# A change to a kernel

A Trainium2 kernel in raw Bass. Each change is traced through the code before it is run; then its result is given, and at the end why.

## The inputs

From the reference program:

~~~python
kernel_name = 'mk_conv_preact_d2_conv_nchw256_r2_e0f8a0'
~~~

The reference program's inputs, by name, type and shape:

~~~text
x: float32 [4, 128, 32, 32]
L0_conv_w_off: float32 [27, 128, 3, 3]
L0_conv_b_off: float32 [27]
L0_conv_weight: float32 [128, 128, 3, 3]
L0_conv_bias: float32 [128]
L0_conv_gamma: float32 [128]
L0_conv_beta: float32 [128]
L1_conv_w1: float32 [128, 128, 3, 3]
L1_conv_gamma1: float32 [128]
L1_conv_beta1: float32 [128]
L1_conv_w2: float32 [128, 128, 3, 3]
L1_conv_gamma2: float32 [128]
L1_conv_beta2: float32 [128]
~~~

## The kernel

This version passes the check below. Parts that the changes do not touch are left out, as marked.

~~~python
from contextlib import ExitStack
import concourse.bass as bass
from concourse import mybir
F32 = mybir.dt.float32
F32R = mybir.dt.float32r
I32 = mybir.dt.int32
ALU = mybir.AluOpType
ACT = mybir.ActivationFunctionType
AX = mybir.AxisListType
B, C, H, W = 4, 128, 32, 32
P = 128
K = 3
TAPS = K * K
HW = H * W
OFFC = 3 * TAPS
GRP = 32
EPS = 1e-5
BIG = 512
# ... lines 19 to 22 left out
HALF = W // 2
COL0 = (0, W - WC)
PAIRS = (H + K - 1) // 2
CH = (PAIRS + 1) // 2
CHUNKS = B * CH
# ... lines 28 to 34 stand in the diff
SPECULATED = 3
RING = 2
ROWS = H + 2
PW = W + 2
TR = P // W
NT = HW // P
TILES = B * NT
def build(nc, x, w_off, b_off, wd, bias, gamma, beta, w1, g1, be1, w2, g2, be2, out):
# ... lines 43 to 47 left out
    with ExitStack() as ctx:
        def sb(name, shape, dt=F32, of=None):
            return (of or ctx).enter_context(nc.sbuf_tensor(name, shape, dt))
        def sem(name):
            return ctx.enter_context(nc.semaphore(name))
        GN0, GN8, GN1, BN1, BN2 = range(5)
        xs = sb("xs", [P, B, HW])
        xb = sb("xb", [P, B, HW])
        xhi = sb("xhi", [P, RING * ROWS, PW], F32R)
        xlo = sb("xlo", [P, RING * ROWS, PW], F32R)
        wraw = [sb(f"wraw{i}", [P, C * TAPS]) for i in range(2)]
        wdhi = sb("wdhi", [P, TAPS, P], F32R)
        wdlo = sb("wdlo", [P, TAPS, P], F32R)
        q1 = sb("q1", [P, TAPS, P], F32R)
# ... lines 62 to 68 stand in the diff
        xtt = sb("xtt", [P, 2, NT, 2, P], F32R)
        patch = sb("patch", [KW, PATCHES, 4, 2, P], F32R)
        zpad = sb("zpad", [K * W, 2 * P])
        ident = sb("ident", [P, P])
# ... lines 73 to 79 stand in the diff
        ci = sb("ci", [P, 4], I32)
        cf = sb("cf", [P, 4])
        coli = sb("coli", [P, K * WC], I32)
        rowi = sb("rowi", [P, WR], I32)
# ... lines 84 to 90 stand in the diff
        st = sb("st", [P, 5, 2 * B, 6])
        mv = sb("mv", [P, 5, B, 2])
# ... lines 93 to 95 left out
        with ExitStack() as own:
            shi = sb("shi", [KW, 2, TAPS * P], F32R, own)
            slo = sb("slo", [KW, 2, TAPS * P], F32R, own)
            vhi = sb("vhi", [P, VSLOTS, TAPS, W], F32R, own)
            vlo = sb("vlo", [P, VSLOTS, TAPS, W], F32R, own)
# ... lines 101 to 110 stand in the diff
            zany = sb("zany", [P, HW], F32, own)
            xwin = sb("xwin", [P, 2, 2, TR, W], F32R, own)
            xnt = sb("xnt", [P, HW], F32, own)
            cols = [sb(f"cols{m}", [P, NT * TR, W], F32, own) for m in range(2)]
            rows = [sb(f"rows{m}", [P, NT * TR, NT], F32, own) for m in range(2)]
            vany = sb("vany", [P, 2, 4, P], F32, own)
            sany = sb("sany", [P, 2, 4, P], F32, own)
            bxf = sb("bxf", [P, TAPS], F32, own)
            byf = sb("byf", [P, NT, TAPS * TR], F32, own)
            colf = sb("colf", [P, W], F32, own)
# ... lines 121 to 127 stand in the diff
        O_PS = PS[:, 7, 0:WROWS * W]
        Q_PS = PS[:, 2, P:P + K * P]
        FZ_PS = [PS[:, m, 0:P] for m in range(2)]
        FO_PS = [PS[:, 2 + m, 0:P] for m in range(2)]
        x_half = [sem(f"x_half{h}") for h in range(2)]
        x_in = [sem(f"x_in{b}") for b in range(B)]
        woff_in, wd_in, w1_in, w2_in, vec_in, boff_in = (
            sem(n) for n in ("woff_in", "wd_in", "w1_in", "w2_in", "vec_in", "boff_in"))
        gps, consts, dch, pads, zeroed, tabs, tab_ok = (
            sem(n) for n in ("gps", "consts", "dch", "pads", "zeroed", "tabs", "tab_ok"))
# ... lines 138 to 143 left out
        woff_t, woff_hi, woff_ok = sem("woff_t"), sem("woff_hi"), sem("woff_ok")
        wd_t, wd_hi, wd_ok = sem("wd_t"), sem("wd_hi"), sem("wd_ok")
        off_mm, off_tail, off_sum, off_t = (sem(n) for n in ("off_mm", "off_tail", "off_sum", "off_t"))
        rep_in = [sem(f"rep_in{b}") for b in range(B)]
        mask_ok, far_in, far_t, far_ok = (sem(n) for n in ("mask_ok", "far_in", "far_t", "far_ok"))
# ... lines 149 to 156 left out
        f_om, f_pos, f_xn, f_xl, f_xw, f_zmm, f_z, f_v, f_s, f_mm, f_y, f_any = (
            sem(n) for n in ("f_om", "f_pos", "f_xn", "f_xl", "f_xw", "f_zmm", "f_z", "f_v", "f_s", "f_mm", "f_y", "f_any"))
# ... lines 159 to 171 left out
        def group_sums(n, b):
            at = images(n, b)
# ... lines 174 to 207 left out
        def taps_at(n, u):
            s = 4 * (n % CH) + 2 * u
            return (K, TAPS) if s == 0 else (0, 2 * K) if s == H else (0, TAPS)
        def weights_at(m, n, part):
            v = m.rearrange("k (t p) -> k t p", p=P)
# ... lines 213 to 220 stand in the diff
        def hat_cols(n):
            return hat[:, n % HATS, TAPS * WR:HAT]
        def v_parts(n, u):
            s = 4 * (n % CH) + 2 * u
# ... lines 225 to 230 left out
            else:
                slot = s % 16
# ... lines 233 to 237 left out
        TAP_ORDER = [[K + 1] + [k for k in range(TAPS) if k != K + 1], [k for k in range(TAPS) if k != K + 1] + [K + 1]]
        def tap_rows(h, k):
            return (1 if (h, k // K) == (0, 0) else 0), H // 2 - (1 if (h, k // K) == (1, K - 1) else 0)
        def tap_out(m, h, k):
            r0, r1 = tap_rows(h, k)
            return square(m)[:, r0:r1, :]
        def tap_in(img, b, h, k):
            r0, r1 = tap_rows(h, k)
            r = b % RING * ROWS + h * (H // 2) + k // K
            return img[:, r + r0:r + r1, k % K:k % K + W]
        PARTS = ((0, 4), (4, TAPS))
        PIECES = ((8, 7), (6, 5, 4), (3, 2), (1, 0))
        def piece_at(n, place):
            m = 2 * n + place - 5
            b, r = m // (2 * CH), m % (2 * CH)
# ... lines 253 to 255 left out
            return p[0:2] if p and p[2] == len(PIECES) - 1 else None
        PIECES_SPECULATED = sum(piece_at(n, place) is not None for n in range(SPECULATED) for place in range(2))
# ... lines 258 to 263 stand in the diff
            for h in range(2):
                sp.dma_start(chunk(xs, h), chunk(x_v, h)).then_inc(x_half[h], 16)
            for b in range(1, B):
                sp.dma_start(xs[:, b, :], x_v[:, b, :]).then_inc(x_in[b], 16)
            sp.dma_start(wraw[0][:, :], w1.rearrange(flat)).then_inc(w1_in, 16)
# ... lines 269 to 275 stand in the diff
            def store_pixels(b):
# ... lines 277 to 289 stand in the diff
                    sp.wait_ge(xt_out[b], 16)
                if n >= PATCHES:
                    sp.wait_ge(v_mm, pairs_through(n - PATCHES))
                    sp.wait_ge(patch_in[n % PATCHES], patches_through(n - PATCHES))
                for m in range(2 * pairs(n)):
# ... lines 295 to 308 stand in the diff
            replicate(2)
            replicate(3)
            for n in range(PATCHES, CHUNKS):
                fetch_patches(n)
            for n in range(CHUNKS - PATCHES, CHUNKS):
                sp.wait_ge(patch_in[n % PATCHES], patches_through(n))
            for n in range(2 * B):
                if n not in ACT_STORES:
                    sp.wait_ge(out_ok[n], 1)
                    sp.dma_start(chunk(out_v, n), ychunk(n)).then_inc(out_done, 16)
            sp.wait_ge(out_done, 16 * 2 * B)
        @block.gpsimd
        def _(pool):
            g = nc.gpsimd
            g.memset(ident[:, :], 1.0).then_inc(gps, 1)
# ... lines 324 to 337 left out
            for img in (xhi, xlo):
                m = img[:, :, :].bitcast(F32)
                by_image = m.rearrange("p (b r) w -> p b r w", b=RING)
                for border in (by_image[:, :, 0, :], by_image[:, :, ROWS - 1, :], by_image[:, :, 1:ROWS - 1, 0:PW:PW - 1]):
                    g.memset(border, 0.0).then_inc(pads, 1)
# ... lines 343 to 349 stand in the diff
            g.iota(colw[:, :], [[1, W]], base=0, channel_multiplier=0).then_inc(consts, 1)
            g.iota(byi[:, :], [[TR, NT], [1, K], [0, K], [1, TR]], base=-1, channel_multiplier=0).then_inc(consts, 1)
            for i, arrived in enumerate((w1_in, w2_in)):
                pool.wait_ge(arrived, 16)
                n = C * TAPS
                for level in range(FOLDS):
                    src = wraw[i] if level == 0 else fold[i]
                    n //= 2
                    g.tensor_tensor(fold[i][:, 0:n], src[:, 0:n], src[:, n:2 * n], ALU.add).then_inc(tern_fold, 1)
                    pool.wait_ge(tern_fold, FOLDS * i + level + 1)
            def distances(n):
# ... lines 361 to 367 stand in the diff
                                om_at(n, 0).unsqueeze(3).to_broadcast([P, K, K, WR]),
                                rtab[:, :].unsqueeze(1).unsqueeze(1).to_broadcast([P, K, K, WR]), ALU.subtract).then_inc(hat_d, 1)
                g.tensor_tensor(hat_cols(n).rearrange("p (y x j) -> p y x j", y=K, x=K),
                                om_at(n, TAPS).unsqueeze(3).to_broadcast([P, K, K, WC]),
                                ctab[:, :, :].unsqueeze(1).to_broadcast([P, K, K, WC]), ALU.subtract).then_inc(hat_d, 1)
# ... lines 373 to 401 left out
        def _(pe):
# ... lines 403 to 406 left out
            for k in range(TAPS):
                last = t.transpose(PS[:, 0, k * OFFC:(k + 1) * OFFC], v[:, k, :], ident[0:OFFC, 0:OFFC])
            last.then_inc(woff_t, 1)
            def turn_deformable(m):
# ... lines 411 to 413 left out
                for k in range(K * m, K * m + K):
                    last = t.transpose(PS[:, 1 + m, (k % K) * P:(k % K + 1) * P], v[:, k, :], ident[:, :])
                last.then_inc(wd_t, 1)
            def group_mean(n, b):
# ... lines 418 to 420 left out
            def group_square(n, b):
# ... lines 422 to 428 left out
            def turn_image(b):
# ... lines 430 to 434 left out
                for k in range(NT):
                    last = t.transpose(T_PS[b % 2][:, k, :], plain(b)[:, k * P:(k + 1) * P], ident[:, :])
                last.then_inc(xt_mm, 1)
            def offset_part(b, h, part):
                if (b, h, part) == (0, 0, 0):
                    pe.wait_ge(xhi_top, 1)
                elif not part:
                    pe.wait_ge(xhi_ok, b + 1)
                else:
                    pe.wait_ge(xlo_ok, b + 1)
                if (b, h) == (1, 1):
# ... lines 446 to 460 stand in the diff
            pe.wait_ge(woff_ok, 1)
            pe.wait_ge(pads, 6)
            for part in range(2):
                for h in range(2):
# ... lines 465 to 476 stand in the diff
                    pe.wait_ge(slo_ok, 2 * n - 1 + part)
                else:
                    pe.wait_ge(xtlo_ok, B)
                m = P if pairs(n) == 2 else P // 2
                for tap in range(PARTS[part][0], min(PARTS[part][1], taps_at(n, pairs(n) - 1)[1])):
                    last = t.transpose(S_PS[:, tap * P:tap * P + m], vt[0:m, n % 2, tap, :], ident[0:m, 0:m])
                last.then_inc(s_mm, 1)
            def sample(n, u):
# ... lines 485 to 491 left out
                elif n == 0:
                    pe.wait_ge(off_sum, 2 * B)
                hi, lo = (m[:, n % 2, :].rearrange("k (t q w) -> k q t w", t=TAPS, q=4) for m in (shi, slo))
                t0, t1 = taps_at(n, u)
                for e in range(2):
                    m = 2 * u + e
                    at = (slice(None), slice(2 * u, 2 * u + 2), slice(t0, t1), slice(e * HALF, (e + 1) * HALF))
# ... lines 499 to 501 left out
                    last = t.matmul(v, patch[:, n % PATCHES, m, 1, :], hi[at], start=False, stop=True)
                last.then_inc(v_mm, 1)
            def combine(b, k, piece):
                if piece == 0:
                    pe.wait_ge(vlo_ok, pair_no(CH * b + 2 * k + 1, 1) + 1)
                    if (b, k) != (0, 0):
                        pe.wait_ge(y_ok, WGRPS * b + k)
                if piece == 1:
                    pe.wait_ge(vlo_ok, pair_no(CH * b + 2 * k + 2, 0) + 1)
                for tap in PIECES[piece]:
                    ky, kx = K - 1 - tap // K, tap % K
                    s = (WROWS * k + ky) % 16
                    hi, lo = (m[:, s:s + WROWS, tap, :] for m in (vhi, vlo))
                    w = K * ky + kx
                    t.matmul(O_PS, wdhi[:, w, :], hi, start=(tap == TAPS - 1), stop=False)
                    t.matmul(O_PS, wdhi[:, w, :], lo, start=False, stop=False)
                    last = t.matmul(O_PS, wdlo[:, w, :], hi, start=False, stop=(tap == 0))
# ... lines 519 to 525 stand in the diff
                    t.transpose(Q_PS[0:6, 0:P], tw[:, 0:6], ident[:, :]).then_inc(tern_tr, 1)
                else:
                    pe.wait_ge(tern_rd, 1)
                    t.matmul(Q_PS[:, P:P + 12], ones[0:6, :], tw[0:6, 8:20], start=True, stop=True).then_inc(tern_bc, 1)
            def turn_ternary(i):
# ... lines 531 to 534 left out
                for k in range(K):
                    last = t.transpose(Q_PS[:, k * P:(k + 1) * P], v[:, i % K * K + k, :], ident[:, :])
                last.then_inc(q_t, 1)
# ... lines 538 to 559 left out
            def slot(n):
                if n >= 0:
                    sample(n, 0)
                if piece_at(n, 0):
                    combine(*piece_at(n, 0))
                if n >= 0:
                    sample(n, 1)
                used = None
                if n >= 0 and n + 1 < CHUNKS:
                    pe.wait_ge(slo_ok, 2 * n + 4)
                    used = beside(n)
                if n + 2 < CHUNKS:
                    turn_weights_out(n + 2, 0)
                if piece_at(n, 1):
                    combine(*piece_at(n, 1))
                if n + 2 < CHUNKS:
                    if used:
                        pe.wait_ge(*used)
                    turn_weights_out(n + 2, 1)
            def conv_part(q, b, h, part, done):
                src, ready = ((xhi, xhi_ok), (xlo, xlo_ok))[part] if done is c1_mm else ((xhi, r1hi_ok), (xlo, r1lo_ok))[part]
                pe.wait_ge(ready, B + b + 1 if done is c1_mm else 2 * b + h + 1 + (h == 0))
                for i, k in enumerate(TAP_ORDER[part]):
                    last = t.matmul(tap_out(PS[:, 2 * b + h, :], h, k), q[:, k, :], tap_in(src, b, h, k),
                                    start=(i == 0 and part == 0), stop=(i == TAPS - 1 and part == 1))
                if part:
                    last.then_inc(done, 1)
            def convolutions():
# ... lines 588 to 597 left out
                        for sums, n, i in between.get((b, m - 1 if b == 0 else m), ()):
                            sums(n, i)
# ... lines 600 to 609 stand in the diff
            near = pe.value_load(fari[0:1, 0:1], min_val=0, max_val=1)
            with pe.If(near == 1):
                for n in range(SPECULATED, CHUNKS):
                    slot(n)
# ... lines 614 to 619 left out
            with pe.Else():
# ... lines 621 to 627 left out
                for b in range(B):
                    with pe.Fori(0, TAPS) as k:
# ... lines 630 to 638 left out
                        for pt in range(NT):
                            pe.wait_ge(f_z, (it + 1) * NT + 2)
                            pe.wait_ge(f_y, it * NT + pt + 1)
                            for j in range(NT):
                                if j % 4 == 0:
                                    pe.wait_ge(f_s, (it * NT + pt) * 2 + j // 4 + 1)
                                last = t.matmul(FO_PS[pt % 2], zany[:, j * P:(j + 1) * P], sany[:, j // 4, j % 4, :],
                                                start=(j == 0), stop=(j == NT - 1))
                            last.then_inc(f_mm, 1)
# ... lines 648 to 656 left out
                for part in range(2):
                    conv_part(q1, 0, 0, part, c1_mm)
                convolutions()
        @block.scalar
        def _(act):
            a = nc.scalar
# ... lines 663 to 674 stand in the diff
                    a.activation(nsm[:, n, 3, images(n, b)], nsm[:, n, 2, images(n, b)], ACT.Sqrt).then_inc(gn_std, 1)
                    return
# ... lines 677 to 682 left out
                a.activation(nsm[:, n, 3, images(n, b)], var, ACT.Sqrt, bias=eps[:, 0:1]).then_inc(gn_std, 1)
            def heads(n, b):
                act.wait_ge(gn_ok, order(n, b) + 1)
                if b >= RING:
                    act.wait_ge(off_mm if n == GN0 else c1_mm, 2 * (b - RING) + 2)
                parts = ((0, H // 2 + 1, xhi_top), (H // 2 + 1, H, xhi_ok)) if (n, b) == (GN0, 0) else ((0, H, xhi_ok),)
                for r0, r1, done in parts:
                    a.activation(inner(xhi, b)[:, r0:r1, :], square(xs[:, b, :])[:, r0:r1, :], ACT.Identity,
                                 bias=shift_of(n, b), scale=scale_of(n, b)).then_inc(done, 1)
            def whole(n, b):
                a.activation(plain(b), xs[:, b, :], ACT.Identity, bias=shift_of(n, b),
                             scale=scale_of(n, b)).then_inc(xn_ok, 1)
            def normalise_y(b):
                act.wait_ge(gn_ok, order(GN8, b) + 1)
                a.activation(plain(b), plain(b), ACT.Identity, bias=shift_of(GN8, b),
# ... lines 698 to 714 stand in the diff
                act.wait_ge(hat_d, 2 * n + 2)
                a.activation(v, v, ACT.Abs).then_inc(hat_a, 1)
                act.wait_ge(hat_a, n + 1)
                a.activation(v, v, ACT.Relu, scale=-1.0, bias=1.0).then_inc(hat_ok, 1)
            def weights_hi(n, part):
                act.wait_ge(s_mm, 2 * n + part + 1)
                if n >= 2:
                    act.wait_ge(v_mm, pairs_through(n - 2))
                a.activation(weights_at(shi[:, n % 2, :], n, part), weights_at(S_PS[:, 0:TAPS * P], n, part),
                             ACT.Copy).then_inc(shi_ok, 1)
            def sampled_hi(n, u):
# ... lines 726 to 728 left out
                for src, places in v_parts(n, u):
                    last = a.activation(places(vhi), src, ACT.Copy)
                last.then_inc(vhi_ok, 1)
# ... lines 732 to 759 left out
            def slot(n):
                if n >= 0:
                    sampled_hi(n, 0)
                if n + 4 < CHUNKS:
                    hats(n + 4)
                if ends_in(n):
                    output(*ends_in(n))
                if n in TURNS:
                    copy_weights(TURNS.index(n))
                if n >= 0:
                    sampled_hi(n, 1)
                if n + 2 < CHUNKS:
                    weights_hi(n + 2, 0)
                    weights_hi(n + 2, 1)
                beside(n)
            def finish():
# ... lines 776 to 785 left out
                for n, hi in [(1, 1), (0, 1), (1, 0)] + [(n, hi) for n in range(2, 2 * B) for hi in (1, 0)]:
# ... lines 787 to 790 left out
                    dst, src, done = ((chunk(r1, n), PS[:, n, :], r1_ok), (chunk_rows(xhi, n), square(PS[:, n, :]), r1hi_ok))[hi]
                    a.activation(dst, src, ACT.Relu, bias=shift_of(BN1, 0), scale=scale_of(BN1, 0)).then_inc(done, 1)
                root(BN2, 0)
                act.wait_ge(gn_ok, order(BN2, 0) + 1)
                for n in range(2 * B):
                    act.wait_ge(f_scaled, n + 1)
                    a.activation(ychunk(n), ychunk(n), ACT.Relu, bias=shift_of(BN2, 0)).then_inc(f_relu, 1)
# ... lines 798 to 804 left out
            for m in range(K):
                act.wait_ge(wd_t, m + 1)
                a.activation(wdhi[:, K * m:K * m + K, :], PS[:, 1 + m, 0:K * P].rearrange("p (k o) -> p k o", k=K),
                             ACT.Copy).then_inc(wd_hi, 1)
            heads(GN0, 1)
# ... lines 810 to 837 stand in the diff
                slot(n)
            act.wait_ge(far_ok, 1)
            near = act.value_load(fari[0:1, 0:1], min_val=0, max_val=1)
            with act.If(near == 1):
                for n in range(SPECULATED, CHUNKS):
                    slot(n)
# ... lines 844 to 847 left out
            with act.Else():
# ... lines 849 to 852 left out
                act.wait_ge(shi_ok, 2 * SPECULATED + 4)
# ... lines 854 to 861 stand in the diff
                    a.activation(inner(xhi, 0), square(xs[:, b, :]), ACT.Identity, bias=shift_of(GN0, b),
                                 scale=scale_of(GN0, b)).then_inc(f_xn, 1)
                    a.activation(xnt[:, :], xs[:, b, :], ACT.Identity, bias=shift_of(GN0, b),
                                 scale=scale_of(GN0, b)).then_inc(f_xn, 1)
                    with act.Fori(0, TAPS) as k:
                        it = b * TAPS + k
                        for j in range(NT):
                            act.wait_ge(f_zmm, it * NT + j + 1)
                            act.wait_ge(f_mm, it * NT)
                            a.activation(zany[:, j * P:(j + 1) * P], FZ_PS[j % 2], ACT.Copy).then_inc(f_z, 1)
# ... lines 872 to 886 left out
        def _(dve):
            d = nc.vector
            steps = [0]
            def link(ins):
                steps[0] += 1
                ins.then_inc(dch, 1)
# ... lines 893 to 899 stand in the diff
            def square_plus(out, a_, c_, scratch):
                if a_.shape[-1] == 1:
                    return d.scalar_tensor_tensor(out=out, in0=a_, scalar=a_, in1=c_, op0=ALU.mult, op1=ALU.add)
                link(d.tensor_tensor(scratch, a_, a_, ALU.mult))
                return d.tensor_tensor(out, scratch, c_, ALU.add)
# ... lines 905 to 910 left out
            def variance(n, b):
                s = small(n, b)
                if n in (BN1, BN2):
                    dve.wait_ge(gn_in, order(n, b) + 1)
                    d.tensor_scalar(s[4], mv[:, n, 0:1, 0], -1.0, None, ALU.mult)
                    d.tensor_scalar(s[7], mv[:, n, 0:1, 1], EPS, -0.5, ALU.add, ALU.mult).then_inc(gn_var, 1)
# ... lines 917 to 942 left out
            def half_stats(n, b, h):
                src = xs[:, b, :] if n != GN8 else plain(b)
                return d.bn_stats(st[:, n, 2 * b + h, :], src[:, h * BIG:(h + 1) * BIG])
            def image_stats(n, b, last=True, halves=(0, 1)):
                for h in halves:
                    if (n, b) == (GN0, 0):
                        dve.wait_ge(x_half[h], 16)
                    ins = half_stats(n, b, h)
                link(ins)
                ins = d.bn_aggr(mv[:, n, b, :], st[:, n, 2 * b:2 * b + 2, :])
# ... lines 953 to 957 left out
            def tails(n, b):
                dve.wait_ge(xn_ok, (B if n == GN1 else 0) + b + 1)
                d.tensor_tensor(inner(xlo, b), square(plain(b)), inner(xhi, b), ALU.subtract).then_inc(xlo_ok, 1)
# ... lines 961 to 998 left out
            def ternary(i):
                dve.wait_ge(tern_b, i + 1)
                d.scalar_tensor_tensor(out=wraw[i][:, :], in0=wraw[i][:, :], scalar=tw[:, 32 + i:33 + i], in1=wscr[:, :],
                                       op0=ALU.is_gt, op1=ALU.subtract).then_inc(tern_ok, 1)
            def tern_step(step):
                if step < 4:
                    weights_extreme(step)
                elif step == 4:
                    weights_sums()
                elif step == 5:
                    weights_reduce()
                elif step == 6:
                    weights_thresholds()
# ... lines 1012 to 1026 stand in the diff
                d.tensor_tensor(weights_at(slo[:, n % 2, :], n, part), weights_at(S_PS[:, 0:TAPS * P], n, part),
                                weights_at(shi[:, n % 2, :], n, part), ALU.subtract).then_inc(slo_ok, 1)
            def sampled_lo(n, u):
# ... lines 1030 to 1032 left out
                for src, places in v_parts(n, u):
                    last = d.tensor_tensor(places(vlo), src, places(vhi), ALU.subtract)
                last.then_inc(vlo_ok, 1)
# ... lines 1036 to 1066 left out
            def slot(n):
                if n >= 0:
                    sampled_lo(n, 0)
                    sums_read(n)
                    sampled_lo(n, 1)
                if n + 2 < CHUNKS:
                    weights_lo(n + 2, 0)
                    weights_lo(n + 2, 1)
                beside(n)
            def finish():
# ... lines 1077 to 1093 left out
                def conv_stats(n, done):
                    for m in range(2 * B):
                        dve.wait_ge(done, m + 1)
                        ins = d.bn_stats(st[:, n, m, :], PS[:, m, :])
# ... lines 1098 to 1103 left out
                d.tensor_scalar(chunk(r1, 0), PS[:, 0, :], scale_of(BN1, 0), shift_of(BN1, 0), ALU.mult, ALU.add).then_inc(r1_first, 1)
                dve.wait_ge(r1_first, 1)
                d.tensor_scalar(chunk(r1, 0), chunk(r1, 0), 0.0, None, ALU.max).then_inc(r1_first, 1)
                for n in range(2 * B):
                    dve.wait_ge(r1_ok, n) if n else dve.wait_ge(r1_first, 2)
                    dve.wait_ge(r1hi_ok, n + 1 + (n == 0))
                    d.tensor_tensor(chunk_rows(xlo, n), square(chunk(r1, n)), chunk_rows(xhi, n), ALU.subtract).then_inc(r1lo_ok, 1)
# ... lines 1111 to 1114 left out
                for n in range(2 * B):
                    d.scalar_tensor_tensor(out=ychunk(n), in0=PS[:, n, :], scalar=scale_of(BN2, 0), in1=chunk(r1, n),
                                           op0=ALU.mult, op1=ALU.add).then_inc(f_scaled, 1)
                for n in range(POOL_CHUNKS, 2 * B):
                    dve.wait_ge(f_relu, n + 1)
                    d.tensor_tensor(ychunk(n), ychunk(n), chunk(xs, n), ALU.add).then_inc(out_ok[n], 1)
            image_stats(GN0, 0)
# ... lines 1122 to 1129 stand in the diff
            tails(GN0, 0)
            scale_shift(GN0, 1)
            for m in range(K):
                dve.wait_ge(wd_hi, m + 1)
                d.tensor_tensor(wdlo[:, K * m:K * m + K, :], PS[:, 1 + m, 0:K * P].rearrange("p (k o) -> p k o", k=K),
                                wdhi[:, K * m:K * m + K, :], ALU.subtract).then_inc(wd_ok, 1)
# ... lines 1136 to 1145 left out
            link(d.scalar_tensor_tensor(out=cf[:, 0:1], in0=cf[:, 2:3], scalar=float(COL0[1]), in1=cf[:, 1:2],
                                        op0=ALU.mult, op1=ALU.subtract))
            d.tensor_scalar(ctab[:, :, :], ctab[:, :, :], cf[:, 0:1], None, ALU.add).then_inc(tab_ok, 1)
            d.tensor_scalar(rtab[:, :], rtab[:, :], cf[:, 3:4], None, ALU.subtract).then_inc(tab_ok, 1)
            deviation(GN0, 2)
            tails(GN0, 1)
            scale_shift(GN0, 2)
            def pixels_lo(b):
# ... lines 1154 to 1188 stand in the diff
                slot(n)
            dve.wait_ge(far_ok, 1)
            before = steps[0]
            near = dve.value_load(fari[0:1, 0:1], min_val=0, max_val=1)
            with dve.If(near == 1):
                for n in range(SPECULATED, CHUNKS):
                    slot(n)
                finish()
# ... lines 1197 to 1203 stand in the diff
                d.tensor_copy(byf[:, :, :].rearrange("p t n -> p (t n)"), byi[:, :])
                d.tensor_copy(bxf[:, :], bxi[:, :])
                d.tensor_copy(colf[:, :], colw[:, :]).then_inc(f_pos, 1)
                dve.wait_ge(f_pos, 2)
                d.tensor_scalar(bxf[:, :], bxf[:, :], cf[:, 1:2], None, ALU.add)
                d.tensor_scalar(rowj[:, :], colf[:, 0:NT], float(TR), cf[:, 2:3], ALU.mult, ALU.add).then_inc(f_pos, 1)
                dve.wait_ge(f_pos, 3)
                for b in range(B):
# ... lines 1212 to 1218 left out
                    d.tensor_copy(m_, o[:, :, 2 * TAPS:OFFC, :]).then_inc(f_pos, 1)
# ... lines 1220 to 1230 left out
                for b in range(B):
# ... lines 1232 to 1234 left out
                    with dve.Fori(0, TAPS) as k:
                        it = b * TAPS + k
                        done = [0]
                        def step(ins):
# ... lines 1239 to 1249 left out
                        at = (slice(None), slice(b * NT, (b + 1) * NT), bass.ds(k * TR, TR))
# ... lines 1251 to 1307 left out
~~~

## The check

Each version is built for the chip and then run in the instruction-level simulator with its race detector on. The run must end, and the outputs must be finite and agree with the reference within bounds. A version can fail by a data race, a semaphore race, a deadlock, NaN or inf, wrong values, a read of memory that it has not written, or a refusal by the build. The simulator fills memory that was never written with NaN and refuses most reads of bytes that still belong to an earlier tile.

## Change 1, to the kernel above

~~~diff
--- before.py
+++ after.py
@@ -28,7 +28,7 @@
 HAT = TAPS * (WR + WC)
 HATS = 4
 PATCHES = 4
-OMROWS = 4 * CH
+STACK = 3 * GRP
 VSLOTS = 18
 WROWS = 8
 WGRPS = H // WROWS
@@ -62,7 +62,7 @@
         with ExitStack() as own:
             wscr = sb("wscr", [P, C * TAPS], F32, own)
         q2 = sb("q2", [P, TAPS, P], F32R)
-        omr = sb("omr", [P, B, OMROWS, GRP])
+        omr = sb("omr", [P, B, K + 1, CH, GRP])
         hat = sb("hat", [P, HATS, HAT])
         rowm = sb("rowm", [P, 2, TAPS, WR])
         vt = sb("vt", [P, 2, TAPS, KW])
@@ -73,7 +73,7 @@
         g32 = sb("g32", [P, P])
         g16 = sb("g16", [P, P])
         ones = sb("ones", [P, P])
-        boffc = sb("boffc", [GRP, 1])
+        boffc = sb("boffc", [STACK, 1])
         warm = sb("warm", [GRP, 1])
         eps = sb("eps", [P, 1])
         vec = sb("vec", [P, 8])
@@ -84,7 +84,7 @@
         ctab = sb("ctab", [P, K, WC])
         rtab = sb("rtab", [P, WR])
         fari = sb("fari", [1, 1], I32)
-        far = sb("far", [GRP, B + 2])
+        far = sb("far", [P, B + 2])
         bxi = sb("bxi", [P, TAPS], I32)
         byi = sb("byi", [P, NT * TAPS * TR], I32)
         colw = sb("colw", [P, W], I32)
@@ -101,10 +101,9 @@
         with ExitStack() as own:
             sb("gap", [P, 2, 2, TAPS * P], F32, own)
             woff_raw = sb("woff_raw", [OFFC, C * TAPS], F32, own)
-            woffT = sb("woffT", [P, TAPS, P], F32R, own)
+            woffT = sb("woffT", [P, 2, K, STACK], F32R, own)
             wd_raw = sb("wd_raw", [P, C * TAPS], F32, own)
-            omt = sb("omt", [GRP, 2, BIG], F32, own)
-            omh = sb("omh", [GRP, 2, BIG], F32, own)
+            omc = sb("omc", [STACK, 2, ROWS * W], F32, own)
         with ExitStack() as own:
             omu = sb("omu", [P, B * H, GRP], F32, own)
             px, py, mask = (sb(n, [P, TILES, TAPS * TR], F32, own) for n in ("px", "py", "mask"))
@@ -121,7 +120,8 @@
             rowj = sb("rowj", [P, NT], F32, own)
         r1 = sb("r1", [P, B, HW])
         PS = ctx.enter_context(nc.psum_tensor("PS", [P, 2 * B, BIG], F32))
-        OFF_PS = [PS[:, 4 + m, :] for m in range(4)]
+        OFF_PS = [PS[0:STACK, 4 + m, :] for m in range(4)]
+        OM_PS = [PS[:, 4 + m, 0:4 * STACK].rearrange("p (j y c) -> p j y c", j=4, y=K) for m in range(4)]
         T_PS = [PS[:, 2 * m:2 * m + 2, :].rearrange("p a (k c) -> p (a k) c", c=P) for m in range(2)]
         S_PS = PS[0:KW, 0:3, :].rearrange("p a n -> p (a n)")
         V_PS = [PS[:, 3 + 2 * u:5 + 2 * u, 0:2 * TAPS * HALF] for u in range(2)]
@@ -213,8 +213,8 @@
             t0, t1 = PARTS[part]
             return v[:, t0:t1, :] if pairs(n) == 2 else v[:, t0:min(t1, 2 * K), 0:P // 2]
         def om_at(n, ch):
-            at = 4 * (n % CH) * GRP + ch + 2 * K
-            m = omr[:, n // CH, :, :].rearrange("p j c -> p (j c)")[:, at:at + K * (GRP - K)]
+            at = (n % CH) * GRP + ch + 2 * K
+            m = omr[:, n // CH, :, :, :].rearrange("p y j c -> p (y j c)")[:, at:at + K * (CH * GRP - K)]
             return m.rearrange("p (y c) -> p y c", y=K)[:, :, 0:K]
         def hat_rows(n):
             return hat[:, n % HATS, 0:TAPS * WR]
@@ -258,6 +258,9 @@
         assert PIECES_SPECULATED == 1
         TERN = SPECULATED
         TURNS = [TERN + m for m in (11, 12, 13, 14, 15, 20)]
+        woff_sum = PS[:, 0, 0:TAPS * OFFC].rearrange("p (y x o) -> p x y o", y=K, x=K)
+        def woff_part(lo):
+            return woffT[:, lo, :, :].rearrange("p x (y g) -> p x y g", y=K)[:, :, :, 0:OFFC]
         block = ctx.enter_context(nc.Block())
         @block.sync
         def _(sp):
@@ -269,7 +272,7 @@
             sp.dma_start(wraw[1][:, :], w2.rearrange(flat)).then_inc(w2_in, 16)
             for i, v in enumerate((bias, gamma, beta, g1, be1, g2, be2)):
                 sp.dma_start(vec[:, i:i + 1], v.rearrange("(c a) -> c a", a=1)).then_inc(vec_in, 16)
-            sp.wait_ge(pads, 9)
+            sp.wait_ge(pads, 10)
             for b in range(B + 1):
                 r = b * (H + K) * W
                 sp.dma_start(xt[r:r + K * W, :], zpad[:, :]).then_inc(zpad_out, 16)
@@ -277,13 +280,12 @@
                 sp.wait_ge(xtlo_ok, b + 1)
                 sp.dma_start(pixels(b), xtt[:, b % 2, :, :, :].rearrange("p k a c -> p k (a c)").bitcast(F32)).then_inc(xt_out[b], 16)
             def replicate(b):
-                sp.wait_ge(off_t, 2 * b + 2)
                 sp.wait_ge(mask_ok, b + 1)
-                for q in range(1, 4):
-                    j = max(0, 2 - q)
-                    n = H + 2 - q - j
-                    sp.dma_start(omr[q * GRP:(q + 1) * GRP, b, j:j + n, :],
-                                 omr[0:GRP, b, j + q:j + q + n, :]).then_inc(rep_in[b], 16)
+                for ky in range(1, K):
+                    for src, dst, j in ((0, ky * GRP, 0), (P - ky * GRP, 0, 1)):
+                        n = P - ky * GRP if j == 0 else ky * GRP
+                        sp.dma_start(omr[dst:dst + n, b, K - 1 - ky, j:j + H // 4, :],
+                                     omr[src:src + n, b, K - 1, 0:H // 4, :]).then_inc(rep_in[b], 16)
             def fetch_patches(n):
                 b = n // CH
                 if n % CH == 0:
@@ -295,14 +297,14 @@
                     r, c = b * (H + K) + 4 * (n % CH) + 2 * (m // 2), COL0[m % 2]
                     sp.dma_start(patch[:, n % PATCHES, m, :, :].rearrange("p a c -> p (a c)").bitcast(F32),
                                  xt_rows[r:r + WR, c:c + WC, :]).then_inc(patch_in[n % PATCHES], 16)
+            store_pixels(0)
             replicate(0)
-            store_pixels(0)
-            store_pixels(1)
             sp.wait_ge(zpad_out, 16 * (B + 1))
             fetch_patches(0)
+            store_pixels(1)
             fetch_patches(1)
+            replicate(1)
             store_pixels(2)
-            replicate(1)
             fetch_patches(2)
             fetch_patches(3)
             store_pixels(3)
@@ -343,7 +345,8 @@
             g.iota(ci[:, 0:1], [[0, 1]], base=0, channel_multiplier=1).then_inc(tabs, 1)
             g.iota(coli[:, :], [[-1, K], [1, WC]], base=1, channel_multiplier=0).then_inc(tabs, 1)
             g.iota(rowi[:, :], [[1, WR]], base=-2, channel_multiplier=0).then_inc(tabs, 1)
-            for border in (omr[:, :, 0:2, :], omr[:, :, H - 1:OMROWS, :], zpad[:, :]):
+            for border in (omr[:, :, :, 0:CH:CH - 1, :].rearrange("p b y j c -> p (b y) j c"), omc[:, :, 0:W],
+                           omc[:, :, (H + 1) * W:ROWS * W], zpad[:, :]):
                 g.memset(border, 0.0).then_inc(pads, 1)
             g.memset(ones[:, :], 1.0).then_inc(consts, 1)
             g.iota(bxi[:, :], [[0, K], [1, K]], base=-1, channel_multiplier=0).then_inc(consts, 1)
@@ -361,7 +364,7 @@
                 if n == 0:
                     pool.wait_ge(tab_ok, 2)
                 if n % CH == 0:
-                    pool.wait_ge(rep_in[n // CH], 48)
+                    pool.wait_ge(rep_in[n // CH], 64)
                 if n >= HATS:
                     pool.wait_ge(vt_ok, n - HATS + 1)
                 g.tensor_tensor(hat_rows(n).rearrange("p (y x r) -> p y x r", y=K, x=K),
@@ -446,15 +449,27 @@
                     pe.wait_ge(gn_var, order(GN0, 2) + 1)
                 if b >= 2:
                     pe.wait_ge(off_sum, 2 * b + h - 3)
-                for i, k in enumerate(TAP_ORDER[part]):
-                    last = t.matmul(tap_out(OFF_PS[(2 * b + h) % 4], h, k), woffT[:, k, :], tap_in((xhi, xlo)[part], b, h, k),
-                                    start=(i == 0 and part == 0), stop=(i == TAPS - 1 and part == 1))
+                r = b % RING * ROWS + 1 + h * (H // 2)
+                for kx, lo in PASSES[part]:
+                    last = t.matmul(OFF_PS[(2 * b + h) % 4], woffT[:, lo, kx, :], (xhi, xlo)[part][:, r:r + H // 2, kx:kx + W],
+                                    start=(part, lo, kx) == (0, 0, 0), stop=(part, kx) == (1, K - 1))
                     for sums, n, at in SUMS.get((b, h, part), ()):
-                        if i == at:
+                        if (kx, lo) == at:
                             sums(GN0, n)
                 if part:
                     last.then_inc(off_mm, 1)
-            SUMS = {(0, 0, 0): ((group_mean, 1, 2), (group_square, 1, 6)), (0, 1, 1): ((group_mean, 2, 2), (group_square, 2, 6))}
+            PASSES = [[(kx, lo) for lo in range(2) for kx in range(K)], [(kx, 0) for kx in range(K)]]
+            def turn_offsets(b):
+                pe.wait_ge(off_tail, 2 * b + 2)
+                for j in range(H // 4):
+                    for ky in range(K):
+                        at = slice(ky * GRP, ky * GRP + GRP)
+                        last = t.transpose(OM_PS[(2 * b + j // 4) % 4][:, j % 4, ky, :],
+                                           omc[at, b % 2, (4 * j + ky) * W:(4 * j + ky) * W + P], ident[at, at])
+                    if j % 4 == 3:
+                        last.then_inc(off_t, 1)
+            SUMS = {(0, 0, 0): ((group_mean, 1, (2, 0)), (group_square, 1, (2, 1))),
+                    (0, 0, 1): ((group_mean, 2, (2, 0)),), (0, 1, 1): ((group_square, 2, (2, 0)),)}
             def offset_conv(b, h):
                 for part in range(2):
                     offset_part(b, h, part)
@@ -465,12 +480,14 @@
                     offset_part(0, h, part)
             turn_image(0)
             offset_conv(1, 0)
+            turn_offsets(0)
+            offset_conv(1, 1)
             turn_image(1)
-            offset_conv(1, 1)
+            offset_conv(2, 0)
             turn_image(2)
-            offset_conv(2, 0)
+            turn_offsets(1)
+            offset_conv(2, 1)
             turn_image(3)
-            offset_conv(2, 1)
             def turn_weights_out(n, part):
                 pe.wait_ge(vt_ok, n + 1)
                 if n:
@@ -519,7 +536,7 @@
                 last.then_inc(o_mm, 1)
             def far_turn():
                 pe.wait_ge(far_in, 1)
-                t.transpose(PS[0:1, 2, P:P + GRP], far[:, B:B + 1], ident[0:GRP, 0:GRP]).then_inc(far_t, 1)
+                t.transpose(PS[0:1, 2, P:2 * P], far[:, B:B + 1], ident[:, :]).then_inc(far_t, 1)
             def tern_sums(step):
                 if step == 0:
                     pe.wait_ge(tern_in, 1)
@@ -600,10 +617,12 @@
                 for b in range(B):
                     for m in range(4):
                         conv_part(q2, b, m // 2, m % 2, c2_mm)
+            offset_conv(3, 0)
+            turn_offsets(2)
             slot(-2)
-            offset_conv(3, 0)
+            offset_conv(3, 1)
             slot(-1)
-            offset_conv(3, 1)
+            turn_offsets(3)
             for n in range(SPECULATED):
                 slot(n)
             pe.wait_ge(far_ok, 1)
@@ -663,12 +682,11 @@
             act.dma_start(woff_raw[:, :], w_off.rearrange(flat)).then_inc(woff_in, 16)
             act.dma_start(wd_raw[:, :], wd.rearrange(flat)).then_inc(wd_in, 16)
             act.wait_ge(zeroed, 2)
-            act.dma_start(boffc[0:OFFC, :], b_off.rearrange("(c a) -> c a", a=1)).then_inc(boff_in, 16)
+            act.dma_start(boffc[GRP:GRP + OFFC, :], b_off.rearrange("(c a) -> c a", a=1)).then_inc(boff_in, 16)
             a.activation(warm[:, :], warm[:, :], ACT.Sqrt)
             act.wait_ge(zeroed, 4)
             act.wait_ge(woff_t, 1)
-            a.activation(woffT[:, :, 0:OFFC], PS[:, 0, 0:TAPS * OFFC].rearrange("p (k o) -> p k o", k=TAPS),
-                         ACT.Copy).then_inc(woff_hi, 1)
+            a.activation(woff_part(0), woff_sum, ACT.Copy).then_inc(woff_hi, 1)
             def root(n, b):
                 if n in (GN8, GN1):
                     act.wait_ge(gn_var, order(n, b) + 1)
@@ -698,17 +716,21 @@
                              scale=scale_of(GN8, b)).then_inc(y_norm, 1)
             def tail(n):
                 act.wait_ge(off_mm, n + 1)
-                if n >= 2:
-                    act.wait_ge(off_sum, n - 1)
-                a.activation(omt[:, n % 2, :], OFF_PS[n % 4][GRP:2 * GRP, :], ACT.Copy).then_inc(off_tail, 1)
+                b, h = n // 2, n % 2
+                if n == 0:
+                    act.wait_ge(boff_in, 16)
+                if b >= 2 and h == 0:
+                    act.wait_ge(off_t, 2 * (b - 2) + 2)
+                a.activation(omc[:, b % 2, (1 + h * (H // 2)) * W:(1 + (h + 1) * (H // 2)) * W], OFF_PS[n % 4],
+                             ACT.Identity, bias=boffc[:, 0:1]).then_inc(off_tail, 1)
             def pixels_hi(b):
                 act.wait_ge(xt_mm, b + 1)
                 if b >= 2:
                     act.wait_ge(xt_out[b - 2], 16)
                 a.activation(xtt[:, b % 2, :, 0, :], T_PS[b % 2], ACT.Copy).then_inc(xthi_ok, 1)
             def masks(b):
-                act.wait_ge(off_t, 2 * b + 2)
-                v = omr[0:GRP, b, 2:2 + H, 2 * TAPS:OFFC]
+                act.wait_ge(off_sum, 2 * b + 2)
+                v = omr[:, b, K - 1, 0:H // 4, 2 * TAPS:OFFC]
                 a.activation(v, v, ACT.Sigmoid).then_inc(mask_ok, 1)
             def hats(n):
                 v = hat[:, n % HATS, :]
@@ -810,28 +832,28 @@
             whole(GN0, 1)
             root(GN0, 2)
             tail(0)
+            tail(1)
             pixels_hi(0)
-            tail(1)
             heads(GN0, 2)
+            tail(2)
             whole(GN0, 2)
             masks(0)
-            tail(2)
+            tail(3)
             pixels_hi(1)
-            tail(3)
             heads(GN0, 3)
             whole(GN0, 3)
             hats(0)
+            tail(4)
+            pixels_hi(2)
             masks(1)
-            pixels_hi(2)
-            tail(4)
+            tail(5)
             hats(1)
             pixels_hi(3)
-            tail(5)
+            tail(6)
             slot(-2)
             masks(2)
-            tail(6)
+            tail(7)
             slot(-1)
-            tail(7)
             masks(3)
             act.wait_ge(vec_in, 7 * 16)
             for n in range(SPECULATED):
@@ -854,8 +876,10 @@
                 act.wait_ge(slo_ok, 2 * SPECULATED + 4)
                 act.wait_ge(vlo_ok, pairs_through(SPECULATED - 1))
                 for q in range(4):
-                    a.activation(omu[q * GRP:(q + 1) * GRP, :, :].rearrange("p (b h) c -> p b (h c)", b=B),
-                                 omr[0:GRP, :, 2:2 + H, :].rearrange("p b h c -> p b (h c)"), ACT.Copy).then_inc(f_om, 1)
+                    for r in range(4):
+                        a.activation(omu[q * GRP:(q + 1) * GRP, :, :].rearrange("p (m r) c -> p m r c", r=4)[:, :, r, :]
+                                     .rearrange("p (b j) c -> p b j c", b=B),
+                                     omr[r * GRP:(r + 1) * GRP, :, K - 1, 0:H // 4, :], ACT.Copy).then_inc(f_om, 1)
                 act.sem_inc(f_z, 2)
                 for b in range(B):
                     act.wait_ge(f_xw, b * TAPS * NT * 2) if b else None
@@ -893,7 +917,7 @@
                 dve.wait_ge(dch, steps[0])
             d.memset(warm[:, :], 0.0).then_inc(zeroed, 1)
             d.memset(boffc[:, :], 0.0).then_inc(zeroed, 1)
-            d.memset(woffT[:, :, :].bitcast(F32), 0.0).then_inc(zeroed, 1)
+            d.memset(woffT[:, :, :, :].bitcast(F32), 0.0).then_inc(zeroed, 1)
             d.memset(eps[:, :], EPS).then_inc(zeroed, 1)
             def small(n, b):
                 return [nsm[:, n, i, images(n, b)] for i in range(10)]
@@ -1012,15 +1036,15 @@
                 elif step < 11:
                     (below, ternary)[(step - 7) % 2]((step - 7) // 2)
             def largest(b):
-                dve.wait_ge(off_t, 2 * b + 2)
-                ins = d.tensor_reduce(far[:, b:b + 1], omr[0:GRP, b, 2:2 + H, 0:2 * TAPS], AX.XY, ALU.max,
+                dve.wait_ge(off_sum, 2 * b + 2)
+                ins = d.tensor_reduce(far[:, b:b + 1], omr[:, b, K - 1, 0:H // 4, 0:2 * TAPS], AX.XY, ALU.max,
                                       apply_absolute_value=True)
                 if b == B - 1:
                     link(ins)
                     d.tensor_reduce(far[:, B:B + 1], far[:, 0:B], AX.X, ALU.max).then_inc(far_in, 1)
             def reach():
                 dve.wait_ge(far_t, 1)
-                link(d.tensor_reduce(far[0:1, B + 1:B + 2], PS[0:1, 2, P:P + GRP], AX.X, ALU.max))
+                link(d.tensor_reduce(far[0:1, B + 1:B + 2], PS[0:1, 2, P:2 * P], AX.X, ALU.max))
                 d.tensor_scalar(fari[0:1, 0:1], far[0:1, B + 1:B + 2], float(REACH), None, ALU.is_le).then_inc(far_ok, 1)
             def weights_lo(n, part):
                 dve.wait_ge(shi_ok, 2 * n + part + 1)
@@ -1122,8 +1146,7 @@
             deviation(GN0, 0)
             scale_shift(GN0, 0)
             dve.wait_ge(woff_hi, 1)
-            d.tensor_tensor(woffT[:, :, GRP:GRP + OFFC], PS[:, 0, 0:TAPS * OFFC].rearrange("p (k o) -> p k o", k=TAPS),
-                            woffT[:, :, 0:OFFC], ALU.subtract).then_inc(woff_ok, 1)
+            d.tensor_tensor(woff_part(1), woff_sum, woff_part(0), ALU.subtract).then_inc(woff_ok, 1)
             dve.wait_ge(x_in[1], 16)
             image_stats(GN0, 1)
             deviation(GN0, 1)
@@ -1154,35 +1177,28 @@
                 dve.wait_ge(xthi_ok, b + 1)
                 d.tensor_tensor(xtt[:, b % 2, :, 1, :], T_PS[b % 2], xtt[:, b % 2, :, 0, :], ALU.subtract).then_inc(xtlo_ok, 1)
             def offsets(n):
-                dve.wait_ge(off_tail, n + 1)
-                if n >= 2:
-                    dve.wait_ge(off_t, n - 1)
-                d.scalar_tensor_tensor(out=omh[:, n % 2, :], in0=OFF_PS[n % 4][0:GRP, :], scalar=boffc[:, 0:1],
-                                       in1=omt[:, n % 2, :], op0=ALU.add, op1=ALU.add).then_inc(off_sum, 1)
-                dve.wait_ge(off_sum, n + 1)
-                r = 2 + n % 2 * (H // 2)
-                d.transpose(omr[0:GRP, n // 2, r:r + H // 2, :].rearrange("p h c -> p (h c)"),
-                            omh[:, n % 2, :]).then_inc(off_t, 1)
-            dve.wait_ge(boff_in, 16)
-            dve.wait_ge(pads, 9)
+                dve.wait_ge(off_t, n + 1)
+                d.tensor_reduce(omr[:, n // 2, K - 1, 4 * (n % 2):4 * (n % 2) + 4, 0:OFFC],
+                                OM_PS[n % 4][:, :, :, 0:OFFC].rearrange("p j y c -> p j c y"), AX.X, ALU.add).then_inc(off_sum, 1)
+            dve.wait_ge(pads, 10)
+            pixels_lo(0)
             offsets(0)
-            pixels_lo(0)
             offsets(1)
             tails(GN0, 2)
+            largest(0)
+            pixels_lo(1)
+            tails(GN0, 3)
+            pixels_lo(2)
             offsets(2)
-            pixels_lo(1)
             offsets(3)
-            tails(GN0, 3)
-            largest(0)
-            pixels_lo(2)
+            largest(1)
+            pixels_lo(3)
             offsets(4)
-            pixels_lo(3)
             offsets(5)
-            largest(1)
+            largest(2)
             slot(-2)
-            largest(2)
+            slot(-1)
             offsets(6)
-            slot(-1)
             offsets(7)
             largest(3)
             for n in range(SPECULATED):
@@ -1197,7 +1213,7 @@
                 near_steps = steps[0]
             with dve.Else():
                 steps[0] = before
-                dve.wait_ge(f_om, 4)
+                dve.wait_ge(f_om, 16)
                 d.tensor_scalar(ci[:, 1:2], ci[:, 0:1], 5, None, ALU.logical_shift_right).then_inc(f_pos, 1)
                 dve.wait_ge(f_pos, 1)
                 d.tensor_copy(cf[:, 2:3], ci[:, 1:2])
~~~

### Trace

1. The hunks in order.
   - Constants: OMROWS goes and STACK = 96 arrives.
   - omr becomes [P, B, 3+1, 9, 32], boffc [96,1], far [128,6].
   - woffT becomes [P,2,3,96]; omt and omh give way to omc [96,2,34*32].
   - OFF_PS is cut to partitions 0:96 of banks 4..7, and OM_PS views the same banks. om_at has new strides. woff_sum and woff_part are new.
   - SP: pads 10, four replicate DMAs per image, new order of stores.
   - Pool: four border memsets instead of three, rep_in wait 64.
   - PE: offset conv in 6+3 passes, new turn_offsets, new order, far_turn over 128.
   - ACT: boff DMA to 32:59, woff_part(0), tail writes omc, masks on 128 partitions, new order, 16 omu copies.
   - DVE: memset, largest, reach, woff_part(1), offsets as a reduce, new order, f_om 16.

2. Space. omr held 4*36*32*4 = 18432 bytes and now 4*4*9*32*4 = 18432. woffT falls from 4608 to 2304. omt+omh were 8192 and omc is 8704. The total shrinks by 1792 bytes.

3. Arithmetic of the conv. woff_part puts channel o of row tap y at column y*32+o. A pass multiplies image rows r..r+15, r = 1+16h within the padded image, shifted by kx, so partition ky*32+o holds the partial sum of one row tap. omc stores image row i at row i+1. turn_offsets reads omc row 4j+ky for 128 pixels, which is image row 4j+ky-1, as tap ky requires. boffc is nonzero only at 32..58, so the bias enters once. Passes: hi image times hi and lo weights, then lo image times hi weights. start is at (0,0,0) and stop at (1,2). The values agree.

4. om_at. Stride per y is 288-3 = 285, and the base adds 6: y=0 starts at ch+6, y=1 at 288+ch+3, y=2 at 576+ch. Replicate puts the shift by ky in slot 2-ky: 128-32ky partitions at j 0..7, the remaining 32ky at j 1..8. Four DMAs give 64, matching `pool.wait_ge(rep_in[n // CH], 64)`. Border columns j=0 and j=8 are zeroed first, behind pads 10 on SP and DVE.

5. Could the new order deadlock? tail(0), tail(1) need off_mm 1, 2, both before PE's turn_offsets(0). That turn waits for off_tail 2 and gives off_t 2; offsets(0), (1) follow; masks(0) needs off_sum 2. offset_conv(2,0) waits for off_sum 1 and xlo_ok 3, which tails(GN0, 2) gives after whole(GN0, 2). DVE's pixels_lo(2) needs pixels_hi(2), placed before masks(1) on ACT, and offsets(2), (3) come after it. Last trip: turn_offsets(3) waits for off_tail 8, tail(7) needs off_mm 8, and `offset_conv(3, 1)` precedes slot(-1). No cycle appears in printed lines.

6. PSUM reuse. OFF_PS n+4 shares a bank with OM_PS n; conv n+4 waits for off_sum n+1, hence the reduce of n. turn_offsets(b) overwrites banks that tails 2b and 2b+1 read, behind off_tail 2b+2. sample(0) waits for off_sum 8 before V_PS. Ordered. omc slot b%2: tail(4) waits for off_t 2, tail(6) for off_t 4. vhi overlays omc, but its first data needs a sample after off_sum 8. Closed too.

7. Who orders the omc borders before their reader? The writers are on Pool:
   `for border in (omr[...], omc[:, :, 0:W], omc[:, :, (H + 1) * W:ROWS * W], zpad[:, :])`, each with `.then_inc(pads, 1)`.
   After six xhi/xlo borders, omr gives pads 7, the omc top 8, the omc bottom 9, zpad 10. The reader is PE: for j=0, ky=0 the transpose takes omc columns 0:128, whose first 32 are the top border; for j=7, ky=2 it takes columns 30*32..34*32, the bottom border included.
   - PE's printed wait on pads is `pe.wait_ge(pads, 6)`, which covers only xhi and xlo.
   - turn_offsets itself waits only for `off_tail`. That comes from ACT tails, which wait for off_mm and boff_in; tail writes rows 1..32 and never touches pads.

8. Could another chain carry pads 9 to PE? DVE waits for `pads, 10`, but only after tails(GN0, 1) and scale_shift(GN0, 2). For turn_offsets(0), PE has needed woff_ok, xlo_ok 2, GN0 statistics and turn_image(0), all fed by DVE or ACT work issued before that wait. DVE's table work depends on iotas counted by `tabs`, which Pool issues before these memsets. pixels_lo(0) and offsets(0) come after the wait, but turn_offsets(0) waits for neither. Lines 430 to 434 and 1136 to 1145 are left out; nothing printed gives them a pads wait. So PE's read of omc's top and bottom rows for b=0 has no order with Pool's memsets, and for b=1 the order arrives through off_sum. In time Pool probably finishes first, yet no semaphore says so.

9. Row tiles in turn_offsets. The three transposes of one j take partitions 0:32, 32:64 and 64:96 as contraction rows, and write OM_PS of one bank on all 128 partitions with no wait between them. The Trainium skill's PSUM page says that different row tiles must not write one bank at the same time, and that two such writes raise PSUM_COLLISION. PE issues them back to back, and the TensorE page says that matmuls in different row groups run concurrently. A second conflict, of the bank kind, whether or not the checker models it.

10. Channels 27..31 of omr. The reduce writes `0:OFFC` only, and the memset covers j=0 and 8. Replicate copies `[..., :]`, all 32 channels, so j 1..7 carry five channels never written. The former DVE transpose wrote all 32. These NaNs go to unused channels: om_at reaches channel 26 at most. This is a read of unwritten bytes by DMA, later than step 7, since it waits for mask_ok.

11. Remaining places. far is written on 128 partitions, and the turn reads a column into bank 2 columns 128:256, beyond S_PS's 1152 columns. boffc's DMA to 32:59 follows `zeroed` 2, and boff_in 16 is awaited at tail(0). tensor_reduce takes one PSUM input and writes SBUF. The omu copies number 4*4 = 16, matching f_om 16.

12. Weighing. The first fault met is in turn_offsets(0): PE reads omc borders with only pads 6 behind it, unordered with Pool's memsets on every schedule. The same instructions put different row tiles into one bank, also a conflict. The unwritten omr channels come later, in the replicate DMA. The forecast is a data race.

Verdict before the run: it fails with a data race (chance of passing: 10 in 100).

### Result

The version failed with a data race.

~~~text
RaceCondition: Single-core race (core 0)
READ(omc) without proper synchronization with prior op WRITE(omc) which is Pool instruction #24, but this READ is only synchronized with Pool instructions through #22.
Prior Instruction I-344 :  PL Memset out=[dt.float32@omc_set:[[2176, 96], [1088, 2], [1, 32]]] mode=Const constant=0  update:S[pads]++1
Current Instruction I-825 :  PE Matmult wait:S[off_tail]>=2 out=[dt.float32@PS_set+2048:[[4096, 128], [1, 32]]] in=[dt.float32@ident_set:[[128, 32], [1, 32]], dt.float32@omc_set:[[2176, 32], [1, 128]]] start_tensor_calc=True stop_tensor_calc=True is_transpose=True tile_size=(32, 128) tile_position=(0, 0) 
~~~

## Trying a fix

Steps 7 and 8 found it: Pool instruction #24 is the `omc[:, :, 0:W]` memset, and I-825 is the `turn_offsets(0)` transpose at `tile_position=(0, 0)`, waiting only `off_tail` 2. PE needs `pads` past both omc borders, beside that first read, so the convolutions are not held.

~~~diff
--- before.py
+++ after.py
@@ -461,4 +461,6 @@
             PASSES = [[(kx, lo) for lo in range(2) for kx in range(K)], [(kx, 0) for kx in range(K)]]
             def turn_offsets(b):
+                if b == 0:
+                    pe.wait_ge(pads, 10)
                 pe.wait_ge(off_tail, 2 * b + 2)
                 for j in range(H // 4):
~~~

The count of ten covers both omc borders, and PE's program order carries it to every later turn. The memsets need nothing from `turn_offsets`, so no cycle appears in printed lines. Two risks stay: row tiles 0, 32 and 64 write one PSUM bank back to back, and the replicate DMAs read omr channels 27 to 31, which the reduce never writes. Either may show once the race is gone. Chance of passing: 62 in 100.

The patched version failed with a data race.

~~~text
PsumBankConflict: PSUM bank conflict (core 0): PE WRITE(PS) and the earlier PE WRITE(PS) both use PSUM bank 4, partitions 0-31, and nothing orders them: the earlier instruction is PE instruction #60 and engine PE is only synchronized with PE instructions through #42. PSUM collision: two Tensor Engine matmuls from different row tiles (stationary operands at SBUF partitions 0 and 32, tiling mode 32x128) write the same PSUM bank quadrant (partitions 0-127 and 0-127) without ordering. The PE array runs different row tiles of one tiling mode concurrently; on trn2 this is NRT error 1004 (PSUM_COLLISION) at 4 or more fp32 columns per matmul and silently wrong sums at 1-2 columns. Order the two with a semaphore wait, or put them on different banks. (neuron-cc's scheduler fences such pairs, in a pass concourse does not run; Tile serializes the accesses to each PSUM bank.)
[cut]
~~~

### A second try, on top of the first

The first fault is gone: the missing `pads` wait was real, and the collision that step 9 named now shows. PE instruction #60 and the write after it use stationary operands at partitions 0 and 32, the slices `at` for ky 0 and 1. Both write `OM_PS` in bank 4 over partitions 0-127, with PE synchronized only through #42. The loop changes row tile at every transpose: for one half, four j times three ky go into one bank with no wait. The three windows start `ky * W` apart, so one plain transpose cannot serve them. A repair must make each row tile finish before the next enters that bank. Grouping by ky needs two waits per bank. Step 10's slip is mended too: the reduce leaves channels 27 to 31 unwritten for the replicate DMAs.

~~~diff
--- before.py
+++ after.py
@@ -144,5 +144,6 @@
         woff_t, woff_hi, woff_ok = sem("woff_t"), sem("woff_hi"), sem("woff_ok")
         wd_t, wd_hi, wd_ok = sem("wd_t"), sem("wd_hi"), sem("wd_ok")
-        off_mm, off_tail, off_sum, off_t = (sem(n) for n in ("off_mm", "off_tail", "off_sum", "off_t"))
+        off_mm, off_tail, off_sum, off_t, off_row = (
+            sem(n) for n in ("off_mm", "off_tail", "off_sum", "off_t", "off_row"))
         rep_in = [sem(f"rep_in{b}") for b in range(B)]
         mask_ok, far_in, far_t, far_ok = (sem(n) for n in ("mask_ok", "far_in", "far_t", "far_ok"))
@@ -464,11 +465,15 @@
                     pe.wait_ge(pads, 10)
                 pe.wait_ge(off_tail, 2 * b + 2)
-                for j in range(H // 4):
+                for h in range(2):
                     for ky in range(K):
                         at = slice(ky * GRP, ky * GRP + GRP)
-                        last = t.transpose(OM_PS[(2 * b + j // 4) % 4][:, j % 4, ky, :],
-                                           omc[at, b % 2, (4 * j + ky) * W:(4 * j + ky) * W + P], ident[at, at])
-                    if j % 4 == 3:
-                        last.then_inc(off_t, 1)
+                        for j in range(4):
+                            r = h * (H // 2) + 4 * j + ky
+                            last = t.transpose(OM_PS[(2 * b + h) % 4][:, j, ky, :],
+                                               omc[at, b % 2, r * W:r * W + P], ident[at, at])
+                        if ky < K - 1:
+                            last.then_inc(off_row, 1)
+                            pe.wait_ge(off_row, 4 * b + 2 * h + ky + 1)
+                    last.then_inc(off_t, 1)
             SUMS = {(0, 0, 0): ((group_mean, 1, (2, 0)), (group_square, 1, (2, 1))),
                     (0, 0, 1): ((group_mean, 2, (2, 0)),), (0, 1, 1): ((group_square, 2, (2, 0)),)}
@@ -1181,6 +1186,6 @@
             def offsets(n):
                 dve.wait_ge(off_t, n + 1)
-                d.tensor_reduce(omr[:, n // 2, K - 1, 4 * (n % 2):4 * (n % 2) + 4, 0:OFFC],
-                                OM_PS[n % 4][:, :, :, 0:OFFC].rearrange("p j y c -> p j c y"), AX.X, ALU.add).then_inc(off_sum, 1)
+                d.tensor_reduce(omr[:, n // 2, K - 1, 4 * (n % 2):4 * (n % 2) + 4, :],
+                                OM_PS[n % 4].rearrange("p j y c -> p j c y"), AX.X, ALU.add).then_inc(off_sum, 1)
             dve.wait_ge(pads, 10)
             pixels_lo(0)
~~~

Each bank now sees three row tiles in turn, with a completed increment between them. off_row rises by four per image, matching `4 * b + 2 * h + ky + 1`, and each wait follows its own increment on PE, so it cannot block. Later writers of those banks wait for off_sum. Channels 27 to 31 come out as zeros, since weights and bias are zero there. One more semaphore is used, and left-out lines may still hide a fault. Chance of passing: 76 in 100.

The patched version passed the check.

The passing run confirms the `pads` wait and the order between row tiles; the patched version was not run on a chip. The patch cures both faults. It gives up overlap of row tiles within a bank, with no other bank's transposes between the two waits. `pads` 10 also counts zpad, where 9 would cover both omc borders. The wider reduce fills channels 27 to 31, but no run tested it alone, so its need is unproven. The second try says that a repair must make each row tile finish before the next enters the bank; as the message says, putting the row tiles on different banks would also do. The first try says that the convolutions are not held; that is so for those before `turn_offsets(0)`, while `offset_conv(1, 1)` and the later ones stand behind the `pads` wait in PE's program order.

## Why change 1 failed

The first rule comes from the message and from the Trainium skill's overview: engines run in parallel and are ordered only by semaphores. Before the change no PE instruction read a border of this kind beyond those of xhi and xlo, which `pe.wait_ge(pads, 6)` covers, and the offset sums reached omr through DVE, which waited for `pads`. A chip could be harmed too: if Pool lagged, leftover bytes would enter the offsets of the first and last image rows. Pool probably finishes first (not run).

The second rule is the one that step 9 takes from the Trainium skill's PSUM page, and the checker does enforce it. PE's queue order is not enough between row tiles of one tiling mode, because the array runs them concurrently. Sharing the partitions of one bank is the conflict, even where the columns differ. Before the change these lines held no such writes: the offset convolution used all 128 contraction rows, and the turn into omr was DVE's `d.transpose` from SBUF.

The trace in hindsight. The forecast was right. Step 7 decided it, with pads 7, 8, 9 and 10 counted correctly, and step 8 closed the indirect route. #22 agrees with its remark on iotas counted by `tabs`. Step 8 rested partly on left-out lines; the message settles that they gave no order.

Step 9 named a second fault, and the run of the first try reached it. That settles what the step had left open: the checker does model row tiles. In the patched version each change of row tile within a bank in one `turn_offsets` waits on `off_row`.

Step 10's unwritten channels 27 to 31 at j 1 to 7 are filled in the patched version by the wider reduce. No run stopped on them, so whether the checker objects stays open.

To carry over. When a change gives a buffer border zeroed on one engine a reader on another, count the semaphore value of each memset and find a wait that brings it to the reader, either on the reader's own engine or through a chain of waits over other engines. When matmuls or transposes at different row tiles of one tiling mode write the same partitions of one PSUM bank, look for a semaphore wait or an explicit drain between them as well.
